# Expert phase: the normalise, transpose and split stages reordered into a per-chunk pipeline over DVE, Pool, PE and ACT, with the scratch for normalised rows moved

A Trainium2 kernel in raw Bass, reviewed for correctness before it was run.

## The reference

~~~python
import numpy as np
import jax
import jax.numpy as jnp
def _softmax(x, axis=-1):
    return jax.nn.softmax(x, axis=axis)
def _gelu(x):
    return jax.nn.gelu(x, approximate=True)
def _silu(x):
    return jax.nn.silu(x)
def _sigmoid(x):
    return jax.nn.sigmoid(x)
def _layernorm(x, axis=-1, eps=1e-05):
    m = jnp.mean(x, axis=axis, keepdims=True)
    v = jnp.var(x, axis=axis, keepdims=True)
    return (x - m) / jnp.sqrt(v + eps)
def _scatter_add(tgt, idx, src, axis=0):
    return tgt.at[idx].add(src)
def _segment_sum(src, seg, n):
    return jax.ops.segment_sum(src, seg, n)
kernel_name = 'mk_hybrid_d1_jaxref_r8_8fa225'
def setup_inputs(seed: int=0):
    np.random.seed(seed)
    _w = jnp.asarray
    def _L0_attn_a_setup():
        import jax, jax.numpy as jnp
        import numpy as np
        HID = 128
        NH = 16
        HD = HID // NH
        WIN = 64
        EPS = 1e-05
        def layernorm(x, g, b):
            m = jnp.mean(x, axis=-1, keepdims=True)
            v = jnp.mean((x - m) ** 2, axis=-1, keepdims=True)
            return (x - m) / jnp.sqrt(v + EPS) * g + b
        def windowed_attention(q, k, v, window_size):
            bh, S, D = q.shape
            scale = float(D) ** (-0.5)
            w2, w4 = (window_size // 2, window_size // 4)
            out = jnp.zeros_like(q)
            for i in range(0, S, w2):
                start = max(0, i - w4)
                end = min(S, i + window_size - w4)
                qw = q[:, start:end] * scale
                kw = k[:, start:end]
                vw = v[:, start:end]
                attn = jax.nn.softmax(jnp.einsum('bqd,bkd->bqk', qw, kw), axis=-1)
                wo = jnp.einsum('bqk,bkd->bqd', attn, vw)
                if i == 0:
                    out = out.at[:, start:end].set(wo)
                else:
                    oe = min(i + w4, S)
                    n = oe - start
                    alphas = jnp.linspace(0.0, 1.0, n).reshape(1, -1, 1)
                    blended = (1 - alphas) * out[:, start:oe] + alphas * wo[:, :n]
                    out = out.at[:, start:oe].set(blended)
                    out = out.at[:, oe:end].set(wo[:, n:end - start])
            return out
        key = jax.random.key(seed)
        ks = jax.random.split(key, 12)
        s = 0.02
        d = {'hidden_states': jax.random.normal(ks[0], (4, 256, HID), jnp.float32), 'ln1_g': jnp.ones((HID,), jnp.float32), 'ln1_b': jnp.zeros((HID,), jnp.float32), 'wq': jax.random.normal(ks[1], (HID, HID), jnp.float32) * s, 'bq': jnp.zeros((HID,), jnp.float32), 'wk': jax.random.normal(ks[2], (HID, HID), jnp.float32) * s, 'bk': jnp.zeros((HID,), jnp.float32), 'wv': jax.random.normal(ks[3], (HID, HID), jnp.float32) * s, 'bv': jnp.zeros((HID,), jnp.float32), 'wproj': jax.random.normal(ks[4], (HID, HID), jnp.float32) * s, 'bproj': jnp.zeros((HID,), jnp.float32), 'ln2_g': jnp.ones((HID,), jnp.float32), 'ln2_b': jnp.zeros((HID,), jnp.float32), 'w1': jax.random.normal(ks[5], (HID, 4 * HID), jnp.float32) * s, 'b1': jnp.zeros((4 * HID,), jnp.float32), 'w2': jax.random.normal(ks[6], (4 * HID, HID), jnp.float32) * s, 'b2': jnp.zeros((HID,), jnp.float32)}
        return d
    _L0_attn_a_in = _L0_attn_a_setup()
    def _L0_attn_b_setup():
        import jax, jax.numpy as jnp
        import numpy as np
        D_MODEL = 128
        N_HEADS = 16
        HEAD_DIM = D_MODEL // N_HEADS
        WINDOW = 128
        def _window_starts(seq_len, window):
            starts = []
            for i in range(0, seq_len, window // 2):
                end = min(i + window, seq_len)
                starts.append(max(0, end - window))
                if end == seq_len:
                    break
            return np.asarray(starts, dtype=np.int32)
        key = jax.random.key(seed)
        ks = jax.random.split(key, 9)
        B, S = (4, 512)
        sc = 1.0 / np.sqrt(D_MODEL)
        return {'x': jax.random.normal(ks[0], (B, S, D_MODEL), jnp.float32), 'Wq': jax.random.normal(ks[1], (D_MODEL, D_MODEL), jnp.float32) * sc, 'bq': jax.random.normal(ks[2], (D_MODEL,), jnp.float32) * 0.02, 'Wk': jax.random.normal(ks[3], (D_MODEL, D_MODEL), jnp.float32) * sc, 'bk': jax.random.normal(ks[4], (D_MODEL,), jnp.float32) * 0.02, 'Wv': jax.random.normal(ks[5], (D_MODEL, D_MODEL), jnp.float32) * sc, 'bv': jax.random.normal(ks[6], (D_MODEL,), jnp.float32) * 0.02, 'Wo': jax.random.normal(ks[7], (D_MODEL, D_MODEL), jnp.float32) * sc, 'bo': jax.random.normal(ks[8], (D_MODEL,), jnp.float32) * 0.02}
    _L0_attn_b_in = _L0_attn_b_setup()
    def _L0_ffn_setup():
        import jax, jax.numpy as jnp
        import numpy as np
        B, T, D = (2, 256, 128)
        E, DFF, TOPK = (8, 512, 2)
        TEMPERATURE = 1.0
        key = jax.random.key(seed)
        k_x, k_w1, k_w2, k_r = jax.random.split(key, 4)
        x = jax.random.normal(k_x, (B, T, D), dtype=jnp.float32)
        W1 = jax.random.normal(k_w1, (E, DFF, D), dtype=jnp.float32) * 0.02
        W2 = jax.random.normal(k_w2, (E, D, DFF), dtype=jnp.float32) * 0.02
        Wr = jax.random.normal(k_r, (E, D), dtype=jnp.float32) * 0.02
        return {'x': x, 'W1': W1, 'W2': W2, 'Wr': Wr}
    _L0_ffn_in = _L0_ffn_setup()
    _d = {'L0_attn_a_hidden_states': _L0_attn_a_in['hidden_states'], 'L0_attn_a_ln1_g': _L0_attn_a_in['ln1_g'], 'L0_attn_a_ln1_b': _L0_attn_a_in['ln1_b'], 'L0_attn_a_wq': _L0_attn_a_in['wq'], 'L0_attn_a_bq': _L0_attn_a_in['bq'], 'L0_attn_a_wk': _L0_attn_a_in['wk'], 'L0_attn_a_bk': _L0_attn_a_in['bk'], 'L0_attn_a_wv': _L0_attn_a_in['wv'], 'L0_attn_a_bv': _L0_attn_a_in['bv'], 'L0_attn_a_wproj': _L0_attn_a_in['wproj'], 'L0_attn_a_bproj': _L0_attn_a_in['bproj'], 'L0_attn_a_ln2_g': _L0_attn_a_in['ln2_g'], 'L0_attn_a_ln2_b': _L0_attn_a_in['ln2_b'], 'L0_attn_a_w1': _L0_attn_a_in['w1'], 'L0_attn_a_b1': _L0_attn_a_in['b1'], 'L0_attn_a_w2': _L0_attn_a_in['w2'], 'L0_attn_a_b2': _L0_attn_a_in['b2'], 'L0_attn_b_Wq': _L0_attn_b_in['Wq'], 'L0_attn_b_bq': _L0_attn_b_in['bq'], 'L0_attn_b_Wk': _L0_attn_b_in['Wk'], 'L0_attn_b_bk': _L0_attn_b_in['bk'], 'L0_attn_b_Wv': _L0_attn_b_in['Wv'], 'L0_attn_b_bv': _L0_attn_b_in['bv'], 'L0_attn_b_Wo': _L0_attn_b_in['Wo'], 'L0_attn_b_bo': _L0_attn_b_in['bo'], 'L0_ffn_W1': _L0_ffn_in['W1'], 'L0_ffn_W2': _L0_ffn_in['W2'], 'L0_ffn_Wr': _L0_ffn_in['Wr']}
    _x0 = _d['L0_attn_a_hidden_states']
    _d['L0_attn_a_hidden_states'] = jax.random.normal(jax.random.fold_in(jax.random.key(seed), 1), (4, 512, 128), dtype=_x0.dtype)
    del _x0
    return _d
def reference(L0_attn_a_hidden_states, L0_attn_a_ln1_g, L0_attn_a_ln1_b, L0_attn_a_wq, L0_attn_a_bq, L0_attn_a_wk, L0_attn_a_bk, L0_attn_a_wv, L0_attn_a_bv, L0_attn_a_wproj, L0_attn_a_bproj, L0_attn_a_ln2_g, L0_attn_a_ln2_b, L0_attn_a_w1, L0_attn_a_b1, L0_attn_a_w2, L0_attn_a_b2, L0_attn_b_Wq, L0_attn_b_bq, L0_attn_b_Wk, L0_attn_b_bk, L0_attn_b_Wv, L0_attn_b_bv, L0_attn_b_Wo, L0_attn_b_bo, L0_ffn_W1, L0_ffn_W2, L0_ffn_Wr):
    def _L0_attn_a_ref(hidden_states, ln1_g, ln1_b, wq, bq, wk, bk, wv, bv, wproj, bproj, ln2_g, ln2_b, w1, b1, w2, b2):
        import jax, jax.numpy as jnp
        import numpy as np
        HID = 128
        NH = 16
        HD = HID // NH
        WIN = 64
        EPS = 1e-05
        def layernorm(x, g, b):
            m = jnp.mean(x, axis=-1, keepdims=True)
            v = jnp.mean((x - m) ** 2, axis=-1, keepdims=True)
            return (x - m) / jnp.sqrt(v + EPS) * g + b
        def windowed_attention(q, k, v, window_size):
            bh, S, D = q.shape
            scale = float(D) ** (-0.5)
            w2, w4 = (window_size // 2, window_size // 4)
            out = jnp.zeros_like(q)
            for i in range(0, S, w2):
                start = max(0, i - w4)
                end = min(S, i + window_size - w4)
                qw = q[:, start:end] * scale
                kw = k[:, start:end]
                vw = v[:, start:end]
                attn = jax.nn.softmax(jnp.einsum('bqd,bkd->bqk', qw, kw), axis=-1)
                wo = jnp.einsum('bqk,bkd->bqd', attn, vw)
                if i == 0:
                    out = out.at[:, start:end].set(wo)
                else:
                    oe = min(i + w4, S)
                    n = oe - start
                    alphas = jnp.linspace(0.0, 1.0, n).reshape(1, -1, 1)
                    blended = (1 - alphas) * out[:, start:oe] + alphas * wo[:, :n]
                    out = out.at[:, start:oe].set(blended)
                    out = out.at[:, oe:end].set(wo[:, n:end - start])
            return out
        B, S, _ = hidden_states.shape
        residual = hidden_states
        x = layernorm(hidden_states, ln1_g, ln1_b)
        q = (x @ wq + bq).reshape(B, S, NH, HD).transpose(0, 2, 1, 3).reshape(B * NH, S, HD)
        k = (x @ wk + bk).reshape(B, S, NH, HD).transpose(0, 2, 1, 3).reshape(B * NH, S, HD)
        v = (x @ wv + bv).reshape(B, S, NH, HD).transpose(0, 2, 1, 3).reshape(B * NH, S, HD)
        ctx = windowed_attention(q, k, v, WIN)
        ctx = ctx.reshape(B, NH, S, HD).transpose(0, 2, 1, 3).reshape(B, S, HID)
        out = ctx @ wproj + bproj + residual
        residual2 = out
        h = layernorm(out, ln2_g, ln2_b)
        h = jax.nn.gelu(h @ w1 + b1, approximate=False)
        h = h @ w2 + b2
        return h + residual2
    def _L0_attn_b_ref(x, Wq, bq, Wk, bk, Wv, bv, Wo, bo):
        import jax, jax.numpy as jnp
        import numpy as np
        D_MODEL = 128
        N_HEADS = 16
        HEAD_DIM = D_MODEL // N_HEADS
        WINDOW = 128
        def _window_starts(seq_len, window):
            starts = []
            for i in range(0, seq_len, window // 2):
                end = min(i + window, seq_len)
                starts.append(max(0, end - window))
                if end == seq_len:
                    break
            return np.asarray(starts, dtype=np.int32)
        B, S, D = x.shape
        q = x @ Wq + bq
        k = x @ Wk + bk
        v = x @ Wv + bv
        starts = _window_starts(S, WINDOW)
        idx = starts[:, None] + np.arange(WINDOW)[None, :]
        idx_j = jnp.asarray(idx)
        qw = q[:, idx_j]
        kw = k[:, idx_j]
        vw = v[:, idx_j]
        scores = jnp.einsum('bwqd,bwkd->bwqk', qw, kw) / np.sqrt(HEAD_DIM)
        attn = jax.nn.softmax(scores, axis=-1)
        out_w = jnp.einsum('bwqk,bwkd->bwqd', attn, vw)
        flat_idx = idx.reshape(-1)
        out = jnp.zeros((B, S, D), x.dtype).at[:, flat_idx].add(out_w.reshape(B, -1, D))
        counts = jnp.zeros((S,), x.dtype).at[flat_idx].add(1.0)
        out = out / counts[None, :, None]
        return out @ Wo + bo
    def _L0_ffn_ref(x, W1, W2, Wr):
        import jax, jax.numpy as jnp
        import numpy as np
        B, T, D = (2, 256, 128)
        E, DFF, TOPK = (8, 512, 2)
        TEMPERATURE = 1.0
        logits = jnp.einsum('btd,ed->bte', x, Wr)
        probs = jax.nn.softmax(logits / TEMPERATURE, axis=-1)
        topk_vals, topk_idx = jax.lax.top_k(probs, TOPK)
        router_weights = topk_vals / topk_vals.sum(-1, keepdims=True)
        one_hot = jax.nn.one_hot(topk_idx, E, dtype=x.dtype)
        gate = jnp.einsum('btk,btke->bte', router_weights, one_hot)
        h = jax.nn.silu(jnp.einsum('btd,efd->btef', x, W1))
        y = jnp.einsum('btef,edf->bted', h, W2)
        out = jnp.einsum('bte,bted->btd', gate, y)
        return out
    x = L0_attn_a_hidden_states
    x = x + _L0_attn_a_ref(_layernorm(x, axis=-1), L0_attn_a_ln1_g, L0_attn_a_ln1_b, L0_attn_a_wq, L0_attn_a_bq, L0_attn_a_wk, L0_attn_a_bk, L0_attn_a_wv, L0_attn_a_bv, L0_attn_a_wproj, L0_attn_a_bproj, L0_attn_a_ln2_g, L0_attn_a_ln2_b, L0_attn_a_w1, L0_attn_a_b1, L0_attn_a_w2, L0_attn_a_b2)
    x = x + _L0_ffn_ref(_layernorm(x, axis=-1), L0_ffn_W1, L0_ffn_W2, L0_ffn_Wr)
    x = x + _L0_attn_b_ref(_layernorm(x, axis=-1), L0_attn_b_Wq, L0_attn_b_bq, L0_attn_b_Wk, L0_attn_b_bk, L0_attn_b_Wv, L0_attn_b_bv, L0_attn_b_Wo, L0_attn_b_bo)
    x = x + _L0_ffn_ref(_layernorm(x, axis=-1), L0_ffn_W1, L0_ffn_W2, L0_ffn_Wr)
    return x
_drawn_inputs = setup_inputs
def setup_inputs(seed=0):
    import zlib
    import numpy as np
    out = dict(_drawn_inputs(seed))
    spreads = {'L0_attn_a_ln1_g': (1.0, 0.6),
     'L0_attn_a_ln1_b': (0.0, 0.8),
     'L0_attn_a_bq': (0.0, 0.8),
     'L0_attn_a_bk': (0.0, 2.0),
     'L0_attn_a_bv': (0.0, 0.494),
     'L0_attn_a_bproj': (0.0, 0.1),
     'L0_attn_a_ln2_g': (1.0, 0.6),
     'L0_attn_a_ln2_b': (0.0, 2.0),
     'L0_attn_a_b1': (0.0, 0.532),
     'L0_attn_a_b2': (0.0, 0.1)}
    factors = {'L0_attn_a_wq': 8.0,
     'L0_attn_a_wk': 8.0,
     'L0_attn_a_wv': 8.0,
     'L0_attn_a_wproj': 3.256,
     'L0_attn_b_bq': 5.339,
     'L0_attn_b_bk': 64.0,
     'L0_attn_b_bv': 4.938,
     'L0_attn_b_bo': 5.557}
    for name, (base, spread) in spreads.items():
        noise = np.random.default_rng([zlib.crc32(name.encode()), seed]).standard_normal(out[name].shape)
        drawn = base * np.exp(spread * noise) if base else spread * noise
        out[name] = jnp.asarray(drawn.astype(out[name].dtype))
    for name, factor in factors.items():
        out[name] = (out[name] * factor).astype(out[name].dtype)
    return out
~~~

## The kernel before

This version passed the check below.

Parts that the change does not touch are left out, as marked.

~~~python
from contextlib import ExitStack
import numpy as np
import concourse.bass as bass
from concourse import mybir
F32 = mybir.dt.float32
BF16 = mybir.dt.bfloat16
ALU = mybir.AluOpType
ACT = mybir.ActivationFunctionType
AXX = mybir.AxisListType.X
P = 128
B, S, D = 4, 512, 128
NT = B * S // P
TB = S // P
EPS = 1e-5
NH, HD, WIN = 16, 8, 64
STEP = WIN // 2
PAD = WIN // 4
SP_ = S + 2 * PAD
HALF = SP_ // 2
NG = 4
PIECES = 4
NPAIR = NH // 2
UNITS = [(k, odd) for k in range(TB) for odd in range(2)]
C0 = [P * k + STEP * odd for k, odd in UNITS]
NU = len(UNITS)
VW = HD + 1
SCALE_A = float(HD) ** -0.5
NW = (S - P) // (P // 2) + 1
SCALE_B = float(1.0 / np.sqrt(8))
NE, DFF = 8, 512
KF = DFF // P
DA = 4 * D
FA = DA // P
COLS = {}
# ... lines 35 to 37 left out
NC_ = sum(w for _, w in COLS.values())
PRIMED = {
# ... lines 40 to 84 left out
def program(nc, a, out):
    ctx = ExitStack()
    with ctx:
        def sb(name, shape, dt=F32):
            return ctx.enter_context(nc.sbuf_tensor(name, shape, dt))
        def sem(name):
            return ctx.enter_context(nc.semaphore(name))
        PS = ctx.enter_context(nc.psum_tensor("PS", [P, 8, 512], F32))
        X = sb("X", [P, NT, D])
        CST = sb("CST", [P, NC_])
        def cst(name):
            o, w = COLS[name]
            return CST[:, o:o + w]
        ident = cst("ident")
        WQ, WK, WV = sb("WQ", [P, D]), sb("WK", [P, D]), sb("WV", [P, D])
        WP, WVP = sb("WP", [64, 2, D]), sb("WVP", [P, D])
        W1A, W2A = sb("W1A", [P, DA]), sb("W2A", [P, FA, D])
        COLA = sb("COLA", [P, 4])
        B1A = sb("B1A", [P, FA])
        ROWS = sb("ROWS", [1, 5, D])
        BVA = sb("BVA", [64, 2])
        WQB, WKB, WVB, WOB = (sb(n, [P, D]) for n in ("WQB", "WKB", "WVB", "WOB"))
        COLB = sb("COLB", [P, 3])
        WRN, WRT = sb("WRN", [NE, D]), sb("WRT", [P, NE])
        W1R, W2R = sb("W1R", [P, NE * KF, D]), sb("W2R", [P, NE, DFF])
        WA = sb("WA", [P, 2, NE, DFF], BF16)
        WB = sb("WB", [P, 2, NE, KF, D], BF16)
        ONES = sb("ONES", [1, P])
# ... lines 113 to 116 left out
        BIASROW = sb("BIASROW", [1, 2, D])
        ST6, T3, MV = sb("ST6", [P, NT, 6]), sb("T3", [P, 4, NT]), sb("MV", [P, NT, 2])
        SM, VE, NHALF = sb("SM", [P, 4, NT]), sb("VE", [P, NT]), sb("NHALF", [P, NT])
        XN, XZ, HZ = (sb(n, [P, TB, D]) for n in ("XN", "XZ", "HZ"))
        XT = sb("XT", [P, SP_])
        QF = sb("QF", [P, 4, HALF])
        HI = sb("HI", [P, 2, HALF], BF16)
        QK = sb("QK", [P, 2, NG, SP_], BF16)
        QKM = sb("QKM", [P, 2, NG, 4, SP_], BF16)
        VB = sb("VB", [P, NU, 2, NPAIR, 2, 2, VW], BF16)
        NM = sb("NM", [P, 2, NH])
        R = sb("R", [P, 2, NH, WIN], BF16)
        PH, PL = sb("PH", [P, 2, NH * WIN], BF16), sb("PL", [P, 2, NH * WIN], BF16)
        PF = sb("PF", [P, 2, NH * WIN])
        DEN = sb("DEN", [P, 2, 2, NPAIR])
        C = sb("C", [P, 2, 2, NPAIR * HD])
        CTE, CTO = sb("CTE", [64, 2, SP_]), sb("CTO", [64, 2, SP_])
        RES2, HT = sb("RES2", [P, TB, D]), sb("HT", [P, S])
        H1 = sb("H1", [P, FA, S])
        FT = H1[:]
        FH, FL = (QKM[:, i].rearrange("p g h c -> p (g h c)")[:, 0:NT * P] for i in range(2))
        PR, PRE = sb("PR", [P, NT, NE]), sb("PRE", [P, NT, NE])
        GT, EQ = (PF[:, i, :].rearrange("p (j a c) -> p j a c", a=NE, c=NE) for i in range(2))
        RK, SE = sb("RK", [P, NT, NE]), sb("SE", [P, NT, NE])
        GS = sb("GS", [P, 4, NT])
        GATE = sb("GATE", [P, NT, NE])
        XR = W1R[:, 0:NT, :]
        HF = W1R[:].rearrange("p (c k a) d -> p c k (a d)", c=2, k=KF)
        HH, HL = (W2R[:, 4 * i:4 * i + 4, :].bitcast(BF16).rearrange("p (c a) (g s) -> p c (a g) s", c=2, s=S)
                  for i in range(2))
        XBT, QB, KB, OT = (H1[:, i, :] for i in range(4))
        window = "p (w c) -> p w c"
        VN, PN, PT = (x.rearrange(window, c=P)[:, 0:NW, :] for x in
                      (PH[:].rearrange("p k c -> p (k c)").bitcast(F32), PF[:, 0, :], PF[:, 1, :]))
        BM, BS = sb("BM", [P, 2, NW]), sb("BS", [P, 2, NW])
        s = {n: sem(n) for n in (
            "ld_const", "ld_x", "ld_x_rest", "ld_qk", "ld_attn", "ld_router", "ld_w1", "ld_w2", "ld_rows",
            "pool_consts", "qk_weights", "qkm_zero", "ones_ready", "nhalf_ready", "bias_ps", "bias_ready",
            "bias_row_ps", "bias_row",
            "wt_ps", "wt_hi", "wt_lo", "wr_ps", "wr_ready",
            "a_steps", "p_steps", "h_steps", "h_var", "h_rstd", "a_xz", "a_xt_ps", "a_xt", "a_qk_ps", "a_qf", "a_qk", "a_mask",
            "a_v_ps", "a_vh", "a_vl", "a_s", "a_nm", "a_r", "a_st", "a_ph", "a_pf", "a_pl",
            "a_o", "a_c", "a_ct_ps", "a_ct", "a_proj_ps", "a_pl_pool", "a_res2", "a_hz", "a_ht_ps",
            "a_ht", "a_h_ps", "a_h1", "a_y_ps", "a_x",
            "f_steps", "f_xz", "f_xt_ps", "f_fh", "f_ft", "f_fl", "f_lg_ps", "f_lg", "f_gate", "f_exp", "a_var", "a_rstd", "f_var", "f_rstd", "b_var", "b_rstd",
            "f_z", "f_hf", "f_hh", "f_hl", "f_y", "f_x",
            "b_steps", "b_in_steps", "b_xz", "b_xt_ps", "b_xt", "b_qk_ps", "b_qk", "b_s", "b_m", "b_p", "b_pn",
# ... lines 164 to 168 left out
        def _(sp):
# ... lines 170 to 182 left out
            load(WV[:], a["wv"], "ld_attn")
            load(X[:, TB:NT, :], xv[:, TB:NT, :], "ld_x_rest")
            for i, n in enumerate(("bproj", "b2", "bo_b")):
                load(ROWS[:, 2 + i, :], a[n].rearrange(row, o=1), "ld_rows")
# ... lines 187 to 200 left out
        LD_QK, LD_ROWS, LD_ATTN = 16 * 6, 16 * 10, 16 * 8
        @block.gpsimd
        def _(pool):
# ... lines 204 to 206 left out
            nc.gpsimd.memset(ONES[:], 1.0).then_inc(s["ones_ready"], 1)
            def rstd(k, name, n, c=TB, o=0):
                pool.wait_ge(s[name + "_var"], n)
                nc.gpsimd.tensor_tensor(SM[:, k, o:o + c], VE[:, o:o + c], NHALF[:, o:o + c], ALU.pow) \
                    .then_inc(s[name + "_rstd"], 1)
            pool.wait_ge(s["nhalf_ready"], 1)
            rstd(0, "a", 1)
            rstd(1, "a", 2)
            for m in range(2):
                nc.gpsimd.memset(QKM[:, m].rearrange("p g h c -> p (g h c)").bitcast(F32), 0.0).then_inc(s["qkm_zero"], 1)
# ... lines 217 to 241 left out
            def probabilities_lo(b, u):
                pool.wait_ge(s["a_pf"], 1 + b * 2 * NU + 2 * u + 2)
                half = slice(512, 1024)
                nc.gpsimd.tensor_tensor(PL[:, u % 2, half], PF[:, u % 2, half], PH[:, u % 2, half], ALU.subtract) \
                    .then_inc(s["a_pl_pool"], 1)
            def units(b):
                for t in range(NU + 1):
                    if t < NU:
                        unit_bias(b, t)
                    if t:
                        probabilities_lo(b, t - 1)
            with pool.Fori(0, B - 1) as b:
                units(b)
                rstd(0, "a", b * 2 + 3)
                rstd(1, "a", b * 2 + 4)
                rstd(0, "h", b + 1, o=TB)
            units(B - 1)
            rstd(0, "h", B, o=TB)
            rstd(0, "f", 1, c=NT)
            with pool.Fori(0, B) as b:
                rstd(0, "b", b + 1)
            rstd(0, "f", 2, c=NT)
        XT_BANK = (4, 5, 6, 4)
        POOL_CONSTS, QK_WEIGHTS = 8, 8
        NWT = 2 * NE
        @block.tensor
        def _(pe):
            mm = nc.tensor.matmul
            for name in PRIMED["tensor"]:
                pe.sem_inc(s[name], 1)
            def tr(dst, src, n=P):
                return nc.tensor.transpose(dst, src, ident[0:n, 0:n])
            def transpose_weights(i):
                e, second = i % NE, i // NE
                if e == 0:
                    pe.wait_ge(s["ld_w2" if second else "ld_w1"], 16)
                if i >= 4:
                    pe.wait_ge(s["wt_lo"], i - 3)
                for k in range(KF):
                    src = W2R[:, e, k * P:k * P + P] if second else W1R[:, e * KF + k, :]
                    last = tr(PS[:, i % 4, k * P:k * P + P], src)
                last.then_inc(s["wt_ps"], 1)
            def x_t(b):
                pe.wait_ge(s["a_xz"], (b + 1) * TB)
                pe.wait_ge(s["a_c"], 1 + b * 2 * NU)
                for j in range(TB):
                    last = tr(PS[:, 5, j * P:j * P + P], XZ[:, j, :])
                last.then_inc(s["a_xt_ps"], 1)
            def project_qk(b, blocks):
                for n in blocks:
# ... lines 292 to 296 left out
                    mm(PS[:, 4 + n % 2, 0:HALF], WQK3[:, m, g, :], XT[:, h * HALF:(h + 1) * HALF],
                       start=True, stop=True).then_inc(s["a_qk_ps"], 1)
            def units(b):
                def scores(u):
                    for k in range(2):
                        pe.wait_ge(s["a_nm"], 1 + b * 2 * NU + max(0, 2 * u + k - 1) if u else b * 2 * NU)
                        for g in (2 * k, 2 * k + 1):
                            for w in range(2):
                                c = C0[u] + WIN * w
                                o = PS[64 * w:64 * w + 64, k, (g % 2) * 256:(g % 2) * 256 + 256]
                                last = mm(o, QK[:, 0, g, c:c + WIN], QKM[:, 1, g, :, c:c + WIN],
                                          start=g % 2 == 0, stop=g % 2 == 1, skip_group_check=True)
                        last.then_inc(s["a_s"], 1)
                def values(u):
                    if u == 0:
                        pe.wait_ge(s["a_res2"], 1 + b)
                    else:
                        pe.wait_ge(s["a_vl"], b * 2 * NU + 2 * u)
                    mm(PS[:, 6, 0:D], XT[:, C0[u]:C0[u] + P], WVP[:], start=True, stop=True) \
                        .then_inc(s["a_v_ps"], 1)
                def scores_t(u):
# ... lines 318 to 344 left out
                def context_t(u):
                    pe.wait_ge(s["a_c"], 1 + b * 2 * NU + 2 * (u + 1))
                    pe.wait_ge(s["a_ct"], 1 + b * 2 * NU + 2 * u)
                    tr(PS[:, 7, 0:P], C[:, u % 2].rearrange("q w c -> q (w c)")).then_inc(s["a_ct_ps"], 1)
                pe.wait_ge(s["a_mask"], (b + 1) * 8)
                for t in range(NU + 3):
# ... lines 351 to 369 left out
            def h_t(b):
                pe.wait_ge(s["a_hz"], (b + 1) * TB)
                for j in range(TB):
                    last = tr(PS[:, 7, j * P:j * P + P], HZ[:, j, :])
                last.then_inc(s["a_ht_ps"], 1)
            def hidden_a(b, f):
                if f == 0:
                    pe.wait_ge(s["a_ht"], b + 1)
                mm(PS[:, f, :], W1A[:, f * P:f * P + P], HT[:], start=True, stop=True).then_inc(s["a_h_ps"], 1)
            def output_a(b):
                pe.wait_ge(s["a_h1"], (b + 1) * FA)
                for j in range(TB):
                    o = PS[:, 6, j * D:j * D + D]
                    mm(o, ONES[:], ROWS[:, 3, :], start=True, stop=False)
                    for k in range(FA):
                        last = mm(o, H1[:, k, j * P:j * P + P], W2A[:, k, :], start=False, stop=k == FA - 1)
                last.then_inc(s["a_y_ps"], 1)
            pe.wait_ge(s["ld_const"], 16)
            x_t(0)
            pe.wait_ge(s["ones_ready"], 1)
            pe.wait_ge(s["qk_weights"], QK_WEIGHTS)
            for m in range(2):
                for g in range(NG):
                    last = mm(PS[:, 7, m * NG + g:m * NG + g + 1], BQK3R[0:1, m, g, :], ONES[0:1, 0:1], start=True,
                              stop=True)
            last.then_inc(s["bias_ps"], 1)
            for n in range(NWT):
                project_qk(0, [n])
                transpose_weights(n)
            pe.wait_ge(s["ld_router"], 16)
            tr(PS[:, 7, P:P + NE], WRN[:], NE).then_inc(s["wr_ps"], 1)
            pe.wait_ge(s["ld_rows"], LD_ROWS)
            pe.wait_ge(s["ld_attn"], LD_ATTN)
            for hh in range(2):
                mm(PS[0:1, 6, 0:D], BVA[:, hh:hh + 1], WP[:, hh, :], start=hh == 0, stop=hh == 1)
            mm(PS[0:1, 6, D:2 * D], COLB[:, 2:3], WOB[:], start=True, stop=True).then_inc(s["bias_row_ps"], 1)
            pe.wait_ge(s["pool_consts"], POOL_CONSTS)
            pe.wait_ge(s["bias_row"], 2)
            pe.wait_ge(s["wr_ready"], 1)
            with pe.Fori(0, B - 1) as b:
                units(b)
                project(b)
                x_t(b + 1)
                h_t(b)
                for f in range(FA):
                    project_qk(b + 1, range(4 * f, 4 * f + 4))
                    hidden_a(b, f)
                output_a(b)
            units(B - 1)
            project(B - 1)
            h_t(B - 1)
            for f in range(FA):
                hidden_a(B - 1, f)
            output_a(B - 1)
            def experts(f):
                for c in range(B):
                    pe.wait_ge(s["f_xz"], f * NT + (c + 1) * TB)
                    if c == 3:
                        pe.wait_ge(s["f_fl"], f * B + 1)
                    for j in range(TB):
                        last = tr(PS[:, XT_BANK[c], j * P:j * P + P], XR[:, c * TB + j, :])
                    last.then_inc(s["f_xt_ps"], 1)
                for c in range(B):
                    pe.wait_ge(s["f_ft"], f * B + c + 1)
                    for j in range(TB):
                        t = c * TB + j
                        last = mm(PS[:, 7, t * NE:t * NE + NE], FT[:, c, j * P:j * P + P], WRT[:], start=True, stop=True)
                last.then_inc(s["f_lg_ps"], 1)
                pe.wait_ge(s["f_fl"], (f + 1) * B)
                def hidden(e, c):
                    i = f * NE * B + e * B + c
                    for k in range(KF):
                        if isinstance(e, int) and e == 0 and c == 0:
                            pe.wait_ge(s["f_hh"], 1 + f * NE * B * KF)
                        else:
                            pe.wait_ge(s["f_hh"], 1 + i * KF - KF + k + 1)
                        o = PS[:, k, :]
                        wh, wl = WA[:, 0, e, k * P:k * P + P], WA[:, 1, e, k * P:k * P + P]
                        xh, xl = FH[:, c * S:c * S + S], FL[:, c * S:c * S + S]
                        mm(o, wh, xh, start=True, stop=False)
                        mm(o, wh, xl, start=False, stop=False)
                        mm(o, wl, xh, start=False, stop=True).then_inc(s["f_z"], 1)
                def outputs(e, c):
                    i = f * NE * B + e * B + c
                    pe.wait_ge(s["f_hl"], (i + 1) * KF)
                    pe.wait_ge(s["f_x"], i + 1)
                    for j in range(TB):
                        o = PS[:, 4 + c % 2, j * D:j * D + D]
                        for k in range(KF):
                            hh, hl = HH[:, c % 2, k, j * P:j * P + P], HL[:, c % 2, k, j * P:j * P + P]
                            mm(o, hh, WB[:, 0, e, k, :], start=k == 0, stop=False)
                            mm(o, hh, WB[:, 1, e, k, :], start=False, stop=False)
                            last = mm(o, hl, WB[:, 0, e, k, :], start=False, stop=k == KF - 1)
                    last.then_inc(s["f_y"], 1)
                hidden(0, 0)
                with pe.Fori(0, NE - 1) as e:
                    for c in range(B):
                        hidden(e if c < B - 1 else e + 1, (c + 1) % B)
                        outputs(e, c)
                for c in range(B):
                    if c < B - 1:
                        hidden(NE - 1, c + 1)
                    outputs(NE - 1, c)
            pe.wait_ge(s["a_x"], B)
            experts(0)
            def at(w):
                return w // 4, slice(w % 4 * P, w % 4 * P + P)
            def b_x_t(b):
                pe.wait_ge(s["b_xz"], (b + 1) * TB)
                for j in range(TB):
                    last = tr(PS[:, 6, j * P:j * P + P], XZ[:, j, :])
                last.then_inc(s["b_xt_ps"], 1)
            def b_qk(b):
                pe.wait_ge(s["b_xt"], b + 1)
                pe.wait_ge(s["b_x"], b + 1 if isinstance(b, int) else b)
                mm(PS[:, 7, :], WQB[:], XBT, start=True, stop=True).then_inc(s["b_qk_ps"], 1)
                mm(PS[:, 6, :], WKB[:], XBT, start=True, stop=True).then_inc(s["b_qk_ps"], 1)
            def b_scores(b):
                pe.wait_ge(s["b_qk"], (b + 1) * 2)
                for w in range(NW):
                    c = w * P // 2
                    i, cols = at(w)
                    ins = mm(PS[:, i, cols], QB[:, c:c + P], KB[:, c:c + P], start=True, stop=True)
                    if w in (3, NW - 1):
                        ins.then_inc(s["b_s"], 1)
                for w in range(NW):
                    c = w * P // 2
                    i, cols = at(w)
                    ins = mm(PS[:, 2 + i, cols], XBT[:, c:c + P], WVB[:], start=True, stop=True)
                    if w in (3, NW - 1):
                        ins.then_inc(s["b_v_ps"], 1)
            def b_p_t(b):
                for w in range(NW):
                    i, cols = at(w)
                    if w in (0, 4):
                        pe.wait_ge(s["b_pn"], b * 2 + i + 1)
                    ins = tr(PS[:, i, cols], PN[:, w, :])
                    if w in (3, NW - 1):
                        ins.then_inc(s["b_pt_ps"], 1)
            def b_weighted(b):
                pe.wait_ge(s["b_v"], (b + 1) * 2)
                for w in range(NW):
                    if w in (0, 4):
                        pe.wait_ge(s["b_pt"], b * 2 + w // 4 + 1)
                    c = w // 2 * P
                    last = mm(PS[:, 4 + w % 2, c:c + P], VN[:, w, :], PT[:, w, :], start=True, stop=True)
                last.then_inc(s["b_o"], 1)
            def b_output(b):
                pe.wait_ge(s["b_ot"], b + 1)
                for j in range(TB):
                    o = PS[:, 7, j * D:j * D + D]
                    mm(o, ONES[:], BIASROW[:, 1, :], start=True, stop=False)
                    last = mm(o, OT[:, j * P:j * P + P], WOB[:], start=False, stop=True)
                last.then_inc(s["b_y_ps"], 1)
# ... lines 524 to 541 left out
        def _(act):
# ... lines 543 to 549 left out
            def weights_hi(i):
                e, second = i % NE, i // NE
                act.wait_ge(s["wt_ps"], i + 1)
                o = WB[:, 0, e].rearrange("p k d -> p (k d)") if second else WA[:, 0, e, :]
                fn(o, PS[:, i % 4, :], ACT.Copy).then_inc(s["wt_hi"], 1)
            def x_t(b):
                act.wait_ge(s["a_xt_ps"], b + 1)
                for dst, src, w in ((PAD, 0, S), (0, 0, PAD), (PAD + S, S - PAD, PAD)):
# ... lines 558 to 566 left out
            def units(b):
                def values_hi(u):
                    act.wait_ge(s["a_v_ps"], b * NU + u + 1)
                    for w in range(2):
                        rows = slice(64 * w, 64 * w + 64)
                        fn(VB[rows, u, 0, :, :, w, 0:HD].rearrange("q p h d -> q (p h) d"),
                           PS[rows, 6, 0:D].rearrange("q (c d) -> q c d", d=HD), ACT.Copy,
                           scale=cst("valid")[rows, u:u + 1]).then_inc(s["a_vh"], 1)
                def exponentials(u):
                    buf = u % 2
                    act.wait_ge(s["a_o"], 1 + b * NU + (u - 1 if u >= 2 else 0))
                    for k in range(2):
                        act.wait_ge(s["a_st"], 1 + b * 2 * NU + 2 * u + k + 1)
                        half = slice(512 * k, 512 * k + 512)
                        fn(PH[:, buf, half], PS[:, 2 + k, :], ACT.Exp).then_inc(s["a_ph"], 1)
                        fn(PF[:, buf, half], PS[:, 2 + k, :], ACT.Exp).then_inc(s["a_pf"], 1)
                def context_out(u):
                    k, odd = UNITS[u]
                    act.wait_ge(s["a_ct_ps"], 1 + b * NU + u + 1)
                    for w in range(2):
                        c = C0[u] + WIN * w
                        fn((CTO if odd else CTE)[:, :, c:c + WIN],
                           PS[64 * w:64 * w + 64, 7, 0:P].rearrange("c (h q) -> c h q", h=2), ACT.Copy) \
                            .then_inc(s["a_ct"], 1)
                act.wait_ge(s["a_proj_ps"], 1 + b)
# ... lines 592 to 598 left out
            def h_t(b):
                act.wait_ge(s["a_ht_ps"], b + 1)
                fn(HT[:], PS[:, 7, :], ACT.Identity, scale=COLA[:, 2:3], bias=COLA[:, 3:4]).then_inc(s["a_ht"], 1)
            def gelu(b, k):
                act.wait_ge(s["a_h_ps"], b * FA + k + 1)
                fn(H1[:, k, :], PS[:, k, :], ACT.Gelu, bias=B1A[:, k:k + 1]).then_inc(s["a_h1"], 1)
            x_t(0)
            act.wait_ge(s["bias_ps"], 1)
            fn(BQK3[:, 0, :], PS[:, 7, 0:NG], ACT.Copy, scale=SCALE_A).then_inc(s["bias_ready"], 1)
            fn(BQK3[:, 1, :], PS[:, 7, NG:2 * NG], ACT.Copy).then_inc(s["bias_ready"], 1)
            act.wait_ge(s["bias_ready"], 2)
            for n in range(NWT):
                qk_out(0, [n])
                weights_hi(n)
            act.wait_ge(s["wr_ps"], 1)
            fn(WRT[:], PS[:, 7, P:P + NE], ACT.Copy).then_inc(s["wr_ready"], 1)
            act.wait_ge(s["ld_rows"], LD_ROWS)
            with act.Fori(0, B - 1) as b:
                units(b)
                x_t(b + 1)
                h_t(b)
                for k in range(FA):
                    qk_out(b + 1, range(4 * k, 4 * k + 4))
                    gelu(b, k)
            units(B - 1)
            h_t(B - 1)
            for k in range(FA):
                gelu(B - 1, k)
            def experts(f):
                for c in range(B):
                    act.wait_ge(s["f_xt_ps"], f * B + c + 1)
                    fn(FH[:, c * S:c * S + S], PS[:, XT_BANK[c], :], ACT.Copy).then_inc(s["f_fh"], 1)
                    fn(FT[:, c, :], PS[:, XT_BANK[c], :], ACT.Copy).then_inc(s["f_ft"], 1)
                def silu(e, c):
                    i = f * NE * B + e * B + c
                    for k in range(KF):
                        act.wait_ge(s["f_z"], i * KF + k + 1)
                        if isinstance(e, int) and e == 0 and c < 2:
                            act.wait_ge(s["f_y"], f * NE * B)
                        else:
                            act.wait_ge(s["f_y"], i - 1)
                        fn(HF[:, c % 2, k, :], PS[:, k, :], ACT.Silu).then_inc(s["f_hf"], 1)
                        fn(HH[:, c % 2, k, :], PS[:, k, :], ACT.Silu).then_inc(s["f_hh"], 1)
                silu(0, 0)
                act.wait_ge(s["f_lg"], f + 1)
                fn(PRE[:], PR[:], ACT.Exp).then_inc(s["f_exp"], 1)
                silu(0, 1)
                with act.Fori(0, NE - 1) as e:
                    for c in range(B):
                        silu(e if c < B - 2 else e + 1, (c + 2) % B)
                for c in range(2):
                    silu(NE - 1, c + 2)
            experts(0)
            def b_x_t(b):
                act.wait_ge(s["b_xt_ps"], b + 1)
                fn(XBT, PS[:, 6, :], ACT.Copy).then_inc(s["b_xt"], 1)
            def b_qk(b):
                for m, (dst, bank) in enumerate(((QB, 7), (KB, 6))):
                    act.wait_ge(s["b_qk_ps"], b * 2 + m + 1)
                    fn(dst, PS[:, bank, :], ACT.Identity, bias=COLB[:, m:m + 1]).then_inc(s["b_qk"], 1)
            halves = (slice(0, 4), slice(4, NW))
            def copy_windows(dst, bank, ws, name):
                n = P * (ws.stop - ws.start)
                fn(dst[:, ws, :], PS[:, bank, 0:n].rearrange("p (w c) -> p w c", c=P), ACT.Copy).then_inc(s[name], 1)
            def b_softmax(b):
                act.wait_ge(s["b_m"], b + 1)
                for w in range(NW):
                    cols = slice(w % 4 * P, w % 4 * P + P)
                    fn(PN[:, w, :], PS[:, w // 4, cols], ACT.Exp, scale=SCALE_B, bias=BM[:, 1, w:w + 1],
                       accum_out=BS[:, 0, w:w + 1]).then_inc(s["b_p"], 1)
                for i, ws in enumerate(halves):
# ... lines 670 to 686 left out
        def _(dve):
# ... lines 688 to 691 left out
            def weights_lo(i):
# ... lines 693 to 695 left out
                v.tensor_tensor(lo, PS[:, i % 4, :], hi, ALU.subtract).then_inc(s["wt_lo"], 1)
            def variance(st, tile, var, c=TB, o=0):
                at = slice(o, o + c)
                for j in range(c):
# ... lines 700 to 710 left out
                v.tensor_scalar(VE[:, at], MV[:, at, 1], EPS, None, ALU.add).then_inc(s[var], 1)
            def stats(st, tile, var, n, c=TB):
                variance(st, tile, var, c)
                dve.wait_ge(s[var.replace("var", "rstd")], n)
            def normalise(dst, tile, r, name, c=TB, o=0):
                for j in range(c):
                    v.tensor_scalar(dst[:, j, :], tile(j), MV[:, o + j, 0:1], SM[:, r, o + j:o + j + 1],
# ... lines 718 to 752 left out
            def units(b):
                st.begin(b)
                def maxima(u):
                    for k in range(2):
                        dve.wait_ge(s["a_s"], b * 2 * NU + 2 * u + k + 1)
                        dve.wait_ge(s["a_r"], 1 + b * NU + (u - 1 if u >= 2 else 0))
                        v.tensor_reduce(NM[:, u % 2, 8 * k:8 * k + 8],
                                        PS[:, k, :].rearrange("q (h c) -> q h c", c=WIN), op=ALU.max, axis=AXX,
                                        negate=True).then_inc(s["a_nm"], 1)
                def values_lo(u):
                    dve.wait_ge(s["a_vh"], b * 2 * NU + 2 * u + 2)
# ... lines 764 to 769 left out
                def probabilities_lo(u):
                    half = slice(0, 512)
                    dve.wait_ge(s["a_pf"], 1 + b * 2 * NU + 2 * u + 1)
                    v.tensor_tensor(PL[:, u % 2, half], PF[:, u % 2, half], PH[:, u % 2, half], ALU.subtract) \
                        .then_inc(s["a_pl"], 1)
                def normalised(u):
                    buf = u % 2
                    dve.wait_ge(s["a_o"], 1 + b * NU + u + 1)
# ... lines 778 to 803 left out
            def residual(b):
# ... lines 805 to 807 left out
                hs.settle()
                variance(hs, res, "h_var", o=TB)
                hs.end()
            def residual_normalised(b):
                dve.wait_ge(s["h_rstd"], b + 1)
                normalise(HZ, res, 0, "a_hz", o=TB)
            def output_a(b):
                dve.wait_ge(s["a_y_ps"], b + 1)
# ... lines 816 to 844 left out
            dve.wait_ge(s["ld_x_rest"], 16)
            with dve.Fori(0, B - 1) as b:
                units(b)
                input_variance(b + 1)
                residual(b)
                input_normalised(b + 1)
                residual_normalised(b)
                for n in range(16):
                    split_qk(b + 1, n)
                    if n % 8 == 7:
                        one_head(b + 1, n // 8)
                ps.end()
                output_a(b)
            units(B - 1)
            residual(B - 1)
            residual_normalised(B - 1)
            output_a(B - 1)
            dve.wait_ge(s["a_x"], B)
            F_STEPS = NT + 6 + 9
            def experts(f):
                fs = Steps(dve, s["f_steps"], F_STEPS)
                fs.begin(f)
                x_tile = lambda j: X[:, j, :]
                stats(fs, x_tile, "f_var", f + 1, NT)
                normalise(XR, x_tile, 0, "f_xz", NT)
                for c in range(B):
                    dve.wait_ge(s["f_ft"], f * B + c + 1)
                    cols = slice(S * c, S * c + S)
                    v.tensor_tensor(FL[:, cols], PS[:, XT_BANK[c], :], FH[:, cols], ALU.subtract).then_inc(s["f_fl"], 1)
                def gates():
                    dve.wait_ge(s["f_lg_ps"], f + 1)
                    lg = PS[:, 7, 0:NT * NE].rearrange("p (j e) -> p j e", e=NE)
                    fs.did(v.tensor_reduce(GS[:, 0, :], lg, op=ALU.max, axis=AXX))
                    fs.settle()
                    v.tensor_tensor(PR[:], lg, GS[:, 0, :].unsqueeze(2).to_broadcast([P, NT, NE]), ALU.subtract) \
                        .then_inc(s["f_lg"], 1)
                    dve.wait_ge(s["f_lg"], f + 1)
                    own = PR[:].unsqueeze(3).to_broadcast([P, NT, NE, NE])
                    other = PR[:].unsqueeze(2).to_broadcast([P, NT, NE, NE])
                    fs.did(v.tensor_tensor(EQ, other, own, ALU.is_equal))
                    fs.did(v.tensor_tensor(GT, other, own, ALU.is_gt))
                    fs.settle()
                    low = cst("lower").unsqueeze(1).to_broadcast([P, NT, NE * NE])
                    flat = EQ.rearrange("p j a c -> p j (a c)")
                    fs.did(v.tensor_tensor(flat, flat, low, ALU.mult))
                    fs.settle()
                    fs.did(v.tensor_tensor(GT, GT, EQ, ALU.add))
                    fs.settle()
                    fs.did(v.tensor_reduce(RK[:], GT, op=ALU.add, axis=AXX))
                    fs.settle()
                    dve.wait_ge(s["f_exp"], f + 1)
                    fs.did(v.scalar_tensor_tensor(SE[:], RK[:], 1.5, PRE[:], ALU.is_lt, ALU.mult))
                    fs.settle()
                    fs.did(v.tensor_reduce(GS[:, 1, :], SE[:], op=ALU.add, axis=AXX))
                    fs.settle()
                    fs.did(v.reciprocal(GS[:, 2, :], GS[:, 1, :]))
                    fs.settle()
                    v.tensor_tensor(GATE[:], SE[:], GS[:, 2, :].unsqueeze(2).to_broadcast([P, NT, NE]), ALU.mult) \
                        .then_inc(s["f_gate"], 1)
                    fs.end()
                def hidden_lo(e, c):
                    i = f * NE * B + e * B + c
                    for k in range(KF):
                        dve.wait_ge(s["f_hh"], 1 + i * KF + k + 1)
                        v.tensor_tensor(HL[:, c % 2, k, :], HF[:, c % 2, k, :], HH[:, c % 2, k, :], ALU.subtract) \
                            .then_inc(s["f_hl"], 1)
                def combine(e, c):
                    i = f * NE * B + e * B + c
                    dve.wait_ge(s["f_y"], i + 1)
                    for j in range(TB):
                        t = c * TB + j
                        last = v.scalar_tensor_tensor(X[:, t, :], PS[:, 4 + c % 2, j * D:j * D + D], GATE[:, t, gate_col(e)],
                                                      X[:, t, :], ALU.mult, ALU.add)
                    last.then_inc(s["f_x"], 1)
                def gate_col(e):
                    return bass.ds(e, 1)
                hidden_lo(0, 0)
                gates()
                dve.wait_ge(s["f_gate"], f + 1)
                with dve.Fori(0, NE - 1) as e:
                    for c in range(B):
                        hidden_lo(e if c < B - 1 else e + 1, (c + 1) % B)
                        combine(e, c)
                for c in range(B):
                    if c < B - 1:
                        hidden_lo(NE - 1, c + 1)
                    combine(NE - 1, c)
                dve.wait_ge(s["f_x"], 2 + NE * B * (f + 1))
            experts(0)
            bi = Steps(dve, s["b_in_steps"], TB + 6)
            bs = Steps(dve, s["b_steps"], 2 + 2 + 1)
            def b_variance(b):
                bi.begin(b)
                variance(bi, lambda j: X[:, TB * b + j, :], "b_var")
                bi.end()
            def b_normalised(b):
                dve.wait_ge(s["b_rstd"], b + 1)
                normalise(XZ, lambda j: X[:, TB * b + j, :], 0, "b_xz")
            halves = (slice(0, 4), slice(4, NW))
            def b_max(b):
                bs.begin(b)
                for i, ws in enumerate(halves):
                    dve.wait_ge(s["b_s"], b * 2 + i + 1)
                    n = P * (ws.stop - ws.start)
                    bs.did(v.tensor_reduce(BM[:, 0, ws], PS[:, i, 0:n].rearrange("p (w c) -> p w c", c=P), op=ALU.max,
                                           axis=AXX, negate=True))
                bs.settle()
                v.tensor_scalar(BM[:, 1, :], BM[:, 0, :], SCALE_B, None, ALU.mult).then_inc(s["b_m"], 1)
# ... lines 953 to 988 left out
PREFIX = {"a": "L0_attn_a_", "b": "L0_attn_b_", "f": "L0_ffn_"}
INPUTS = [("x", "L0_attn_a_hidden_states")] \
# ... lines 991 to 994 left out
def kernel(**inputs):
# ... lines 996 to 999 left out
    for name, given in INPUTS:
        arr = np.ascontiguousarray(inputs[given])
        arrays["in_" + name] = arr
        args[name] = nc.dram_tensor("in_" + name, arr.shape, F32, kind="ExternalInput").ap()
    arrays["in_cst"] = constants()
    args["cst"] = nc.dram_tensor("in_cst", (P, NC_), F32, kind="ExternalInput").ap()
    out = nc.dram_tensor("out", (B, S, D), F32, kind="ExternalOutput").ap()
# ... lines 1007 to 1010 left out
~~~

## The change

The expert phase used to finish layernorm, transpose and the bf16 split for all 16 row tiles before its first expert matmul. The change handles rows in four chunks of four tiles, each with its own variance, rstd and normalise. The first hidden layer and its SiLU can then start once chunk 0 is ready, while chunks 2 and 3 are still in preparation. `XR` moves to the upper half of `W1R`, so that early SiLU output in `HF[:, 0]` does not overwrite rows still waiting for transposition.

~~~diff
--- before.py
+++ after.py
@@ -139,9 +139,9 @@
         GT, EQ = (PF[:, i, :].rearrange("p (j a c) -> p j a c", a=NE, c=NE) for i in range(2))
         RK, SE = sb("RK", [P, NT, NE]), sb("SE", [P, NT, NE])
         GS = sb("GS", [P, 4, NT])
         GATE = sb("GATE", [P, NT, NE])
-        XR = W1R[:, 0:NT, :]
+        XR = W1R[:, NE * KF - NT:, :]
         HF = W1R[:].rearrange("p (c k a) d -> p c k (a d)", c=2, k=KF)
         HH, HL = (W2R[:, 4 * i:4 * i + 4, :].bitcast(BF16).rearrange("p (c a) (g s) -> p c (a g) s", c=2, s=S)
                   for i in range(2))
         XBT, QB, KB, OT = (H1[:, i, :] for i in range(4))
@@ -256,12 +256,14 @@
                 rstd(1, "a", b * 2 + 4)
                 rstd(0, "h", b + 1, o=TB)
             units(B - 1)
             rstd(0, "h", B, o=TB)
-            rstd(0, "f", 1, c=NT)
+            for c in range(B):
+                rstd(0, "f", c + 1, o=TB * c)
             with pool.Fori(0, B) as b:
                 rstd(0, "b", b + 1)
-            rstd(0, "f", 2, c=NT)
+            for c in range(B):
+                rstd(0, "f", B + c + 1, o=TB * c)
         XT_BANK = (4, 5, 6, 4)
         POOL_CONSTS, QK_WEIGHTS = 8, 8
         NWT = 2 * NE
         @block.tensor
@@ -421,22 +423,8 @@
             for f in range(FA):
                 hidden_a(B - 1, f)
             output_a(B - 1)
             def experts(f):
-                for c in range(B):
-                    pe.wait_ge(s["f_xz"], f * NT + (c + 1) * TB)
-                    if c == 3:
-                        pe.wait_ge(s["f_fl"], f * B + 1)
-                    for j in range(TB):
-                        last = tr(PS[:, XT_BANK[c], j * P:j * P + P], XR[:, c * TB + j, :])
-                    last.then_inc(s["f_xt_ps"], 1)
-                for c in range(B):
-                    pe.wait_ge(s["f_ft"], f * B + c + 1)
-                    for j in range(TB):
-                        t = c * TB + j
-                        last = mm(PS[:, 7, t * NE:t * NE + NE], FT[:, c, j * P:j * P + P], WRT[:], start=True, stop=True)
-                last.then_inc(s["f_lg_ps"], 1)
-                pe.wait_ge(s["f_fl"], (f + 1) * B)
                 def hidden(e, c):
                     i = f * NE * B + e * B + c
                     for k in range(KF):
                         if isinstance(e, int) and e == 0 and c == 0:
@@ -460,9 +448,28 @@
                             mm(o, hh, WB[:, 0, e, k, :], start=k == 0, stop=False)
                             mm(o, hh, WB[:, 1, e, k, :], start=False, stop=False)
                             last = mm(o, hl, WB[:, 0, e, k, :], start=False, stop=k == KF - 1)
                     last.then_inc(s["f_y"], 1)
+                def x_t(c):
+                    pe.wait_ge(s["f_xz"], f * NT + (c + 1) * TB)
+                    if c == 3:
+                        pe.wait_ge(s["f_fl"], f * B + 1)
+                    for j in range(TB):
+                        last = tr(PS[:, XT_BANK[c], j * P:j * P + P], XR[:, c * TB + j, :])
+                    last.then_inc(s["f_xt_ps"], 1)
+                x_t(0)
+                x_t(1)
+                pe.wait_ge(s["f_fl"], f * B + 1)
                 hidden(0, 0)
+                x_t(2)
+                x_t(3)
+                for c in range(B):
+                    pe.wait_ge(s["f_ft"], f * B + c + 1)
+                    for j in range(TB):
+                        t = c * TB + j
+                        last = mm(PS[:, 7, t * NE:t * NE + NE], FT[:, c, j * P:j * P + P], WRT[:], start=True, stop=True)
+                last.then_inc(s["f_lg_ps"], 1)
+                pe.wait_ge(s["f_fl"], (f + 1) * B)
                 with pe.Fori(0, NE - 1) as e:
                     for c in range(B):
                         hidden(e if c < B - 1 else e + 1, (c + 1) % B)
                         outputs(e, c)
@@ -624,12 +631,8 @@
             h_t(B - 1)
             for k in range(FA):
                 gelu(B - 1, k)
             def experts(f):
-                for c in range(B):
-                    act.wait_ge(s["f_xt_ps"], f * B + c + 1)
-                    fn(FH[:, c * S:c * S + S], PS[:, XT_BANK[c], :], ACT.Copy).then_inc(s["f_fh"], 1)
-                    fn(FT[:, c, :], PS[:, XT_BANK[c], :], ACT.Copy).then_inc(s["f_ft"], 1)
                 def silu(e, c):
                     i = f * NE * B + e * B + c
                     for k in range(KF):
                         act.wait_ge(s["f_z"], i * KF + k + 1)
@@ -638,9 +641,17 @@
                         else:
                             act.wait_ge(s["f_y"], i - 1)
                         fn(HF[:, c % 2, k, :], PS[:, k, :], ACT.Silu).then_inc(s["f_hf"], 1)
                         fn(HH[:, c % 2, k, :], PS[:, k, :], ACT.Silu).then_inc(s["f_hh"], 1)
+                def x_t(c):
+                    act.wait_ge(s["f_xt_ps"], f * B + c + 1)
+                    fn(FH[:, c * S:c * S + S], PS[:, XT_BANK[c], :], ACT.Copy).then_inc(s["f_fh"], 1)
+                    fn(FT[:, c, :], PS[:, XT_BANK[c], :], ACT.Copy).then_inc(s["f_ft"], 1)
+                x_t(0)
+                x_t(1)
                 silu(0, 0)
+                x_t(2)
+                x_t(3)
                 act.wait_ge(s["f_lg"], f + 1)
                 fn(PRE[:], PR[:], ACT.Exp).then_inc(s["f_exp"], 1)
                 silu(0, 1)
                 with act.Fori(0, NE - 1) as e:
@@ -859,17 +870,19 @@
             residual(B - 1)
             residual_normalised(B - 1)
             output_a(B - 1)
             dve.wait_ge(s["a_x"], B)
-            F_STEPS = NT + 6 + 9
+            F_STEPS = B * (TB + 6) + 9
             def experts(f):
                 fs = Steps(dve, s["f_steps"], F_STEPS)
                 fs.begin(f)
-                x_tile = lambda j: X[:, j, :]
-                stats(fs, x_tile, "f_var", f + 1, NT)
-                normalise(XR, x_tile, 0, "f_xz", NT)
-                for c in range(B):
-                    dve.wait_ge(s["f_ft"], f * B + c + 1)
+                def x_tile(c):
+                    return lambda j: X[:, TB * c + j, :]
+                def normalised(c):
+                    dve.wait_ge(s["f_rstd"], f * B + c + 1)
+                    normalise(XR[:, TB * c:TB * c + TB, :], x_tile(c), 0, "f_xz", o=TB * c)
+                def x_lo(c):
+                    dve.wait_ge(s["f_fh"], f * B + c + 1)
                     cols = slice(S * c, S * c + S)
                     v.tensor_tensor(FL[:, cols], PS[:, XT_BANK[c], :], FH[:, cols], ALU.subtract).then_inc(s["f_fl"], 1)
                 def gates():
                     dve.wait_ge(s["f_lg_ps"], f + 1)
@@ -917,9 +930,18 @@
                                                       X[:, t, :], ALU.mult, ALU.add)
                     last.then_inc(s["f_x"], 1)
                 def gate_col(e):
                     return bass.ds(e, 1)
+                for c in range(B):
+                    variance(fs, x_tile(c), "f_var", o=TB * c)
+                    if c:
+                        normalised(c - 1)
+                    if c >= 2:
+                        x_lo(c - 2)
+                normalised(B - 1)
                 hidden_lo(0, 0)
+                x_lo(2)
+                x_lo(3)
                 gates()
                 dve.wait_ge(s["f_gate"], f + 1)
                 with dve.Fori(0, NE - 1) as e:
                     for c in range(B):
~~~

## The check

The check is the build for the chip, then a run in the instruction-level simulator with its race detector on. The run must end, and the outputs must be finite and agree with the reference within bounds. The ways it can end:

A. it passes
B. a data race: two accesses to the same memory (SBUF, PSUM or DRAM) that nothing orders, a PSUM bank conflict among them
C. a semaphore race: a wait that different increments can meet, or an increment or clear that is not ordered with a wait and can change what the wait sees
D. deadlock or hang: instructions wait on each other for ever, whether the build finds the cycle, the simulator stops, or the run times out
E. NaN or inf turns up in an output or on the way
F. wrong values: finite, but they differ from the reference by more than the check allows
G. a read of memory that was never written or still holds another tile's data, or an access out of bounds
H. the build refuses the kernel: no space, an operand or instruction that the hardware rules do not allow, or a check of the builder such as low-precision accumulation
I. the chip stops the program with an error

## The review, before the run

Risks in order.

**1. Banks 4, 5, 6, 4 during the split.** ACT reads bank `XT_BANK[c]` twice: `fn(FH[...])` increments `f_fh`, then `fn(FT[:, c, :], ...)` increments `f_ft`. DVE reads the same bank in `x_lo(c)`. The old code waited for `f_ft`, so both ACT reads had finished. The new code has `dve.wait_ge(s["f_fh"], f * B + c + 1)`, and nothing then orders ACT's FT read against DVE's subtract. Both cover all 128 partitions and 512 columns of one bank.

For c = 0 and 1, DVE has other work first, so the reads may miss each other in time. For c = 2 they should meet:
- After the last SiLU, ACT runs FH2 for about 0.6 µs, then FT2 for another 0.6 µs.
- DVE spends about 0.7 µs on the last `hidden_lo(0, 0)` step, then starts `x_lo(2)` inside FT2.

For c = 3, DVE is probably already waiting when `f_fh` arrives, so it starts together with FT3. The Trainium skill's page "PSUM — Partial Sum Buffer" counts two engines on one bank and quadrant as a collision even when both only read. Elsewhere in the visible code, ACT and DVE take turns on a bank: `values_lo` waits for both `a_vh` increments, and `b_softmax` waits for `b_m`. This is the place that deserves the least trust.

**2. Bank 4 used again by `x_t(3)`.** PE waits for `f_fl >= f*B+1`, which now implies only FH0, not FT0. It also waits for `f_xz >= f*NT+16`. `normalised(3)` follows `x_lo(1)` on DVE, and `x_lo(1)` waited for `f_fh >= f*B+2`. FH1 follows FT0 on in-order ACT, so FT0 is done. Safe, but indirectly.

**3. `XR` against `HF`.** `HF[:, 0]` is `W1R` rows 0–15 and `XR` is rows 16–31, so `silu(0, 0)` is disjoint from it. `silu(0, 1)` writes rows 16–31 only after `f_lg`. That follows `f_lg_ps`, hence all four `x_t`. For f = 1, the final `f_x` wait of f = 0 covers the old `HF[:, 1]` reads. Safe.

**4. Counts.**
- `f_var` and `f_rstd` rise by 4 per call. Pool waits for 1..4, then 5..8; DVE waits for `f*B+c+1`. Match.
- Each variance takes TB + 6 = 10 steps and the gates take 9, so 4·10 + 9 = 49 = `F_STEPS`.
- `f_xz` gets 16 per call and `f_fh`, `f_ft`, `f_fl` get 4 each. Match.

**5. Deadlock.**
- `x_lo(0)` needs FH0, which needs `x_t(0)`, which needs `normalised(0)`, earlier on DVE.
- `hidden(0, 0)` needs `f_fl` 1. SiLU then needs only `f_z` and an `f_y` value already reached.
- PE issues `x_t(2)` after `hidden(0, 0)`, and ACT takes it after `silu(0, 0)`. The orders agree.
- `gates()` needs logits, which need `f_ft` 4. No cycle.

**6. Operands of `hidden`.** `hidden(0, 0)` reads only chunk 0 of `FH` and `FL`, covered by `f_fl`. Later chunks wait for `(f+1)*B`. ACT and DVE write disjoint columns meanwhile.

**7. Later bank use.** `outputs` reuses banks 4 and 5 after PE has waited for all of `f_ft` and `f_fl`. Logits in bank 7 are as before. Banks 0–3 are free for `hidden(0, 0)` through the earlier `a_h1` or `f_hh` waits and the b-phase order.

**8. Small tiles.** `VE`, `SM` and `MV` use disjoint columns with `o=TB * c`, and the h path already used an offset. Pool and DVE also already worked on neighbouring `SM` columns. `normalise` gets a local j, a sliced `XR` and the right offset.

**9. Shapes and numerics.** The arithmetic is unchanged. No new dtype, operand rule, allocation or unwritten read appears.

The one thing left open is the shared-bank read in item 1. It fails if the detector counts read against read, as the chip does, and passes if it needs a write.

Chances: A 0.39, B 0.52, C 0.01, D 0.02, E 0.01, F 0.02, G 0.01, H 0.01, I 0.01.

Forecast: B

## The result

The version failed with a data race.

~~~text
PsumBankConflict: PSUM bank conflict (core 0): DVE READ(PS) and the earlier Activation READ(PS) both use PSUM bank 4, partitions 0-31, and nothing orders them: the earlier instruction is Activation instruction #376 and engine DVE is only synchronized with Activation instructions through #375. Two engines may not access one 2048-byte PSUM bank within the same 32-partition quadrant at the same time, reads included and whether or not their bytes overlap (here partitions 0-127 on Activation and 0-127 on DVE): the bank is one single-ported RAM per partition and the hardware does not arbitrate. On trn2 the NEFF runs to completion and NRT reports TRAINIUM_NC_ERROR_TYPE_PSUM_COLLISION (NRT_EXEC_COMPLETED_WITH_ERR, code 1004), a colliding read can return corrupted data and a colliding Activation or DVE write is mostly dropped; measured for every pairing of a PE write, an Activation read or write and a DVE read or write in one block, clean across quadrants and across banks. Order the two with a semaphore wait, or put them on different banks. (neuron-cc's scheduler fences such pairs, in a pass concourse does not run; Tile serializes the accesses to each PSUM bank.)
Prior Instruction I-3653 : ACT Activation out=[dt.float32@H1_set:[[2048, 128], [1, 512]]] in=[dt.float32@PS_set+2048:[[4096, 128], [1, 512]], 0, 1, 0] func=ActivationFunctionType.Copy  update:S[f_ft]++1
Current Instruction I-5073 : DVE TensorTensor wait:S[f_fh]>=1 out=[dt.bfloat16@QKM_set+8704:[[17408, 128], [1, 512]]] in=[dt.float32@PS_set+2048:[[4096, 128], [1, 512]], dt.bfloat16@QKM_set:[[17408, 128], [1, 512]]] op=AluOpType.subtract  update:S[f_fl]++1
~~~

## The repair

A later version passed the same check. Against the failing version:

~~~diff
--- before.py
+++ after.py
@@ -875,19 +875,19 @@
             def experts(f):
                 fs = Steps(dve, s["f_steps"], F_STEPS)
                 fs.begin(f)
                 def x_tile(c):
                     return lambda j: X[:, TB * c + j, :]
                 def normalised(c):
                     dve.wait_ge(s["f_rstd"], f * B + c + 1)
                     normalise(XR[:, TB * c:TB * c + TB, :], x_tile(c), 0, "f_xz", o=TB * c)
                 def x_lo(c):
-                    dve.wait_ge(s["f_fh"], f * B + c + 1)
+                    dve.wait_ge(s["f_ft"], f * B + c + 1)
                     cols = slice(S * c, S * c + S)
                     v.tensor_tensor(FL[:, cols], PS[:, XT_BANK[c], :], FH[:, cols], ALU.subtract).then_inc(s["f_fl"], 1)
                 def gates():
                     dve.wait_ge(s["f_lg_ps"], f + 1)
                     lg = PS[:, 7, 0:NT * NE].rearrange("p (j e) -> p j e", e=NE)
                     fs.did(v.tensor_reduce(GS[:, 0, :], lg, op=ALU.max, axis=AXX))
                     fs.settle()
                     v.tensor_tensor(PR[:], lg, GS[:, 0, :].unsqueeze(2).to_broadcast([P, NT, NE]), ALU.subtract) \
                         .then_inc(s["f_lg"], 1)
~~~

## Why

The fault is the wait in the new `x_lo`: `dve.wait_ge(s["f_fh"], f * B + c + 1)`. The next DVE instruction reads `PS[:, XT_BANK[c], :]` and subtracts `FH` from it.

On ACT, the new `x_t(c)` reads the same bank twice. The first read is `fn(FH[:, c * S:c * S + S], PS[:, XT_BANK[c], :], ACT.Copy)`, which increments `f_fh`. The second is `fn(FT[:, c, :], PS[:, XT_BANK[c], :], ACT.Copy)`, which increments `f_ft`. A wait on `f_fh` releases DVE when the first read is done, and the second read then has no order against the DVE read. All three accesses span 128 partitions and 512 columns, so every quadrant of the bank is shared.

The operands in the message identify the trip:
- The DVE instruction waits for `S[f_fh]>=1`, so `f * B + c + 1` is 1, which means f = 0 and c = 0.
- Its output is at `QKM_set+8704`. One half of `QKM` holds NG·4·SP_ = 4·4·544 = 8704 elements per partition, so this is the first column of `FL`.
- Its PSUM input is at `PS_set+2048`, and 4·512 = 2048, which is bank 4, `XT_BANK[0]`.
- The ACT instruction writes `H1_set` from offset 0 and updates `f_ft`, so it is the `FT` copy of chunk 0.

The message says DVE is synchronized with Activation only through #375, while the earlier access is #376. ACT issues the two copies of `x_t(0)` back to back, so #375 is the `FH` copy that the wait covers and #376 is the `FT` copy.

Before `x_lo(0)`, DVE has issued `variance` for chunks 0 to 2 and `normalised` for chunks 0 and 1. None of these waits for an ACT instruction after the `FH` copy of chunk 0. The delay they add is not an order.

By the same reading, `x_lo` of chunks 1, 2 and 3 is unordered with its own `FT` copy in banks 5, 6 and 4. The run reported only chunk 0, so those are read from the code.

The repair is one line: `x_lo` waits for `f_ft` at the same count. That is the wait the version before the change had in its loop over `c`. ACT issues the `FT` copy of a chunk after its `FH` copy, so `f_ft` at `f * B + c + 1` covers both PSUM reads and also the `FH` bytes that the subtract uses. All four chunks get the order, in both calls of `experts`. This cures the fault by adding the missing order; it does not hide the accesses from the check. The price is that a subtract may start up to one ACT copy later.

The new wait cannot close a cycle. The `FT` copy needs only `f_xt_ps`, which it already shares with the `FH` copy.

The repair leaves everything else in the change as it was: the `XR` move, the per-chunk `rstd`, the early `hidden(0, 0)` and `silu(0, 0)`, and the new `F_STEPS`. The repaired version passed the same check with them, so they did not cause this failure.

The evidence does not settle whether the two reads overlapped in simulated time. The message argues from missing order alone.

## On a chip

Yes, if the two reads overlap: the Trainium skill's page "PSUM — Partial Sum Buffer" reports that a VectorE read and a ScalarE read of one bank and quadrant raise `PSUM_COLLISION` (status 1004) and mostly return wrong data, reads against reads included. That could corrupt `FL`, the low part of the expert input, or `FT`, the router input. Whether they would overlap on a chip is not run.

## The review in hindsight

The review named the cause and chose the right letter. The deciding step was to set the old `f_ft` wait beside the new `f_fh` wait and conclude that "nothing then orders ACT's FT read against DVE's subtract".

Its side argument about timing was beside the point. It wrote that for c = 0 and 1 "the reads may miss each other in time" and expected chunk 2 to meet. The tool reported chunk 0, from the lack of a semaphore order alone. The code shows that without durations: in DVE's order nothing before `x_lo(0)` waits for an ACT instruction after the `FH` copy.

The doubt that kept A at 0.39, whether read against read counts, is answered by the message's words "reads included". The page the review cited already says so for the chip.

Its chain for `HF` against `XR` and its counts agree with the repaired version passing with those lines unchanged. Its chain for bank 4 in `x_t(3)` went through the `f_fh` wait in `x_lo`, which the repair replaced, so that pass does not test it.

## What to carry to other kernels

When a wait is moved to an earlier semaphore to start a consumer sooner, list every instruction of the other engine that still touches the same PSUM bank after that increment, reads included. The waits must cover the other engine's last earlier access to the bank and quadrant, not only the instruction that produced the bytes needed. Unrelated work in front of the consumer is no order: the detector here asked which instruction the engine was synchronized through. If two readers on different engines are meant to run together, put them on different banks or quadrants.
